# A change to a kernel

A Trainium2 kernel in raw Bass. Each change is traced through the code before it is run; then its result is given, and at the end why.

## The inputs

From the reference program:

~~~python
kernel_name = 'mk_prb_d4_jaxref_r8_e63c30'
~~~

The reference program's inputs, by name, type and shape:

~~~text
L0_attn_x: float32 [4, 1024, 128]
L0_attn_W: float32 [128, 128]
L0_attn_bias: float32 [128]
L0_ffn_W_r: float32 [128, 128]
L0_ffn_W_k: float32 [128, 128]
L0_ffn_W_v: float32 [128, 128]
L0_ffn_mu_r: float32 [128]
L0_ffn_mu_k: float32 [128]
L1_attn_qkv: float32 [128, 3, 16, 64]
L1_attn_out_w: float32 [16, 64, 128]
L1_attn_rpe_bias: float32 [16, 256]
L1_ffn_gate_w: float32 [128, 8]
L1_ffn_gate_b: float32 [8]
L1_ffn_w1: float32 [8, 128, 512]
L1_ffn_b1: float32 [8, 512]
L1_ffn_w2: float32 [8, 512, 128]
L1_ffn_b2: float32 [8, 128]
L1_ffn_ln_g: float32 [128]
L1_ffn_ln_b: float32 [128]
L2_attn_Wq: float32 [128, 128]
L2_attn_Wk: float32 [128, 128]
L2_attn_Wv: float32 [128, 128]
L2_attn_Wo: float32 [128, 128]
L2_ffn_router_w: float32 [128, 8]
L2_ffn_router_b: float32 [8]
L2_ffn_w1: float32 [8, 128, 512]
L2_ffn_b1: float32 [8, 512]
L2_ffn_w2: float32 [8, 512, 128]
L2_ffn_b2: float32 [8, 128]
L2_ffn_ow1: float32 [128, 512]
L2_ffn_ob1: float32 [512]
L2_ffn_ow2: float32 [512, 128]
L2_ffn_ob2: float32 [128]
L3_attn_conv_w: float32 [128, 1, 3]
L3_attn_maa_x: float32 [128]
L3_attn_maa_w: float32 [128]
L3_attn_maa_k: float32 [128]
L3_attn_maa_v: float32 [128]
L3_attn_maa_r: float32 [128]
L3_attn_maa_g: float32 [128]
L3_attn_maa_w1: float32 [128, 160]
L3_attn_maa_w2: float32 [5, 32, 128]
L3_attn_time_decay: float32 [128]
L3_attn_decay_w1: float32 [128, 64]
L3_attn_decay_w2: float32 [64, 128]
L3_attn_Wr: float32 [128, 128]
L3_attn_Wk: float32 [128, 128]
L3_attn_Wv: float32 [128, 128]
L3_attn_Wg: float32 [128, 128]
L3_attn_Wo: float32 [128, 128]
L3_attn_ln_w: float32 [128]
L3_attn_ln_b: float32 [128]
L3_attn_gate_w: float32 [128, 128]
L3_attn_gate_b: float32 [128]
L3_ffn_W_r: float32 [128, 128]
L3_ffn_W_k: float32 [128, 128]
L3_ffn_W_v: float32 [128, 128]
L3_ffn_mu_r: float32 [128]
L3_ffn_mu_k: float32 [128]
~~~

## The kernel

This version passes the check below. Parts that the changes do not touch are left out, as marked.

~~~python
import concourse.bass as bass
from concourse import mybir
from contextlib import ExitStack
import numpy as np
F32 = mybir.dt.float32
BF16 = mybir.dt.bfloat16
U32 = mybir.dt.uint32
I32 = mybir.dt.int32
ALU = mybir.AluOpType
ACT = mybir.ActivationFunctionType
AX = mybir.AxisListType
P = 128
B, T = 4, 1024
# ... lines 14 to 16 left out
CH = 512
# ... lines 18 to 23 left out
    def sb(self, name, shape, dt=F32):
        return self.ctx.enter_context(self.nc.sbuf_tensor(f"{self.tag}_{name}", shape, dt))
    def ps(self, name, shape=(P, CH), dt=F32):
        return self.ctx.enter_context(self.nc.psum_tensor(f"{self.tag}_{name}", list(shape), dt))
    def sem(self, name):
        s = self.nc.alloc_semaphore(f"{self.tag}_{name}")
        self.sems.append(s)
        return s
# ... lines 32 to 35 left out
def load_columns(sp, sem, dst, src, lo=0, hi=None):
    hi = hi or src.shape[1]
    cuts = list(range(lo, hi, 2048)) + [hi]
# ... lines 39 to 42 left out
    ph = Phase(nc, "init")
    loaded, made = ph.sem("loaded"), ph.sem("made")
    small_in, blank, scanned, filled, cut = (ph.sem(n) for n in ("smallin", "blank", "scanned", "filled", "cut"))
    K = P - 1
    H, S = 16, 256
# ... lines 48 to 84 left out
            dve.tensor_tensor_scan(t1[:, K:K + S], G["WA"][0:H, rpe[0]:rpe[0] + S], zero[:, 0:S], 0.0, ALU.add,
                                   ALU.add).then_inc(scanned, 1)
            dve.tensor_scalar(t2, dist, G["WA"][0:H, slopes[0]:slopes[0] + 1], None, ALU.mult).then_inc(cut, 1)
# ... lines 88 to 107 left out
    ph = Phase(nc, tag)
    X, XNT = G["X"], G["XNT"]
    stats = ph.sb("stats", [P, NT, 6])
    mean, half, sq, m2, var, sd, rstd = (ph.sb(n, [P, NT]) for n in ("mean", "half", "sq", "m2", "var", "sd", "rstd"))
# ... lines 112 to 146 left out
            def scaled(h):
                dve.wait_ge(rstd_done, h + 1)
                for c in range(h * H // CT, (h + 1) * H // CT):
                    for n in range(c * CT, (c + 1) * CT):
                        ins = scale(dve, n)
                    ins.then_inc(xn_dve, 1)
# ... lines 153 to 186 left out
    ph = Phase(nc, tag)
# ... lines 188 to 190 left out
    dx, xr, xk, sig, kr, k2, prod, delta = (ph.sb(n, [P, 2, CH]) for n in ("dx", "xr", "xk", "sig", "kr", "k2", "prod", "delta"))
# ... lines 192 to 199 left out
    dx_done, mixed, rk_done, sig_done, relu_done, k2_done, v_done, prod_done, delta_done, tr_done, x_done, wc_psum, wc_done = (
        ph.sem(n) for n in names)
# ... lines 202 to 206 left out
            def mix(c):
                s = c % 2
                dve.tensor_tensor(dx[:, s, :], tokens(c, 1), tokens(c, 0), ALU.subtract).then_inc(dx_done, 1)
                if c >= 2:
                    dve.wait_ge(rk_done, c - 1)
                dve.wait_ge(dx_done, c + 1)
                dve.scalar_tensor_tensor(xr[:, s, :], dx[:, s, :], mu_r, tokens(c, 0), ALU.mult, ALU.add)
                dve.scalar_tensor_tensor(xk[:, s, :], dx[:, s, :], mu_k, tokens(c, 0), ALU.mult, ALU.add).then_inc(mixed, 1)
# ... lines 215 to 227 left out
            def add(c):
                dve.wait_ge(tr_done, c + 1)
                rows = X[:, c * CT:(c + 1) * CT, :]
                dve.tensor_tensor(rows, rows, pst[c % NV][:, :].rearrange("p (k d) -> p k d", k=CT), ALU.add).then_inc(x_done, 1)
# ... lines 232 to 300 left out
def attention(nc, G, tag, wq_all, wk_all, wv_all, wo_all, tab, scale, w1, w2, trips, sp_extra, pool_extra, join=None):
    ph = Phase(nc, tag)
# ... lines 303 to 330 left out
    pA, pC = ([ph.ps(f"{n}{h}") for h in range(2)] for n in "AC")
    pair = ph.ps("B", (P, HG, CH))
# ... lines 333 to 336 left out
    pP = ph.ps("P")
# ... lines 338 to 341 left out
    t_ps, t_sb_a, t_sb_d, pv_ps, o_sb, y_ps, x_sb = (
        ph.sem(n) for n in ("tps", "tsba", "tsbd", "pvps", "osb", "yps", "xsb"))
# ... lines 344 to 717 left out
            def add(bank, p, j, hook):
                if p < 0:
                    return
                if join:
                    join["settled"](dve, hook)
                dve.wait_ge(y_ps, p * 2 + j + 1)
                b = p % B
                xv = groups(X[:, b * TT:(b + 1) * TT, :].rearrange("p (g k) d -> p g (k d)", g=4), j)
                dve.tensor_tensor(xv, xv, bank[:, :].rearrange("p (g t) -> p g t", g=2), ALU.add).then_inc(x_sb, 1)
# ... lines 727 to 765 left out
    ph = Phase(nc, "a2")
# ... lines 767 to 772 left out
    NS = 3
    mix = G["XR"][:, :, :].rearrange("p a b -> p (a b)").rearrange("p (i t c) -> p i t c", i=IT, t=TT)
# ... lines 775 to 809 left out
    e_ps, e_sb, weighed, o_sb, r_inv = (ph.sem(n) for n in ("eps", "esb", "weighed", "osb", "rinvs"))
# ... lines 811 to 814 left out
        half, first_n, without = (0, 0, OUT1) if n < MAXIMA else (1, MAXIMA, OUT0)
# ... lines 816 to 831 left out
    ring = {}
    def take(*use):
        ring[use] = len(ring)
    def take_pair(it, pair):
        for half in range(2):
# ... lines 837 to 1090 left out
    ph = Phase(nc, "a2o")
    X = G["X"]
    mix = G["XR"][:, :, :].rearrange("p a b -> p (a b)").rearrange("p (i t c) -> p i t c", i=4 * B, t=TT)
    rows = ph.sb("rows", [P, 2, CT, 4, 32])
    mT = ph.sb("mT", [P, 2, CH])
    pT = [ph.ps(f"T{i}") for i in range(2)]
    pY = [ph.ps(f"Y{i}") for i in range(2)]
    r_sb, t_ps, t_sb, y_ps, y_sb = (ph.sem(n) for n in ("rsb", "tps", "tsb", "yps", "ysb"))
# ... lines 1099 to 1146 left out
    ph = Phase(nc, "f1r")
    XNT, XR = G["XNT"], G["XR"]
    E, W, TL = 8, R["width"], R["tiles"]
# ... lines 1150 to 1152 left out
    io, lgt, mx, both, cum, tot, run, pos = (ph.sb(n, wide) for n in ("io", "lgt", "mx", "both", "cum", "tot", "run", "pos"))
# ... lines 1154 to 1160 left out
    count, first = ph.sb("count", [P, E]), ph.sb("first", [P, E])
# ... lines 1162 to 1165 left out
    pL, pC, pD, pE = (ph.ps(n) for n in ("L", "C", "D", "E"))
    const, own, bias_sb, bias_ps, lg_ps, both_sb, cnt_ps, dif_sb, ex_sb = (
        ph.sem(n) for n in ("const", "own", "biassb", "biasps", "lgps", "bothsb", "cntps", "difsb", "exsb"))
    ends_sb, ends_ps, past_sb, eid_ps, rows_out = (
        ph.sem(n) for n in ("endssb", "endsps", "pastsb", "eidps", "rowsout"))
# ... lines 1171 to 1275 left out
    ph = Phase(nc, "f1t")
    FC, NW = 4, 3
    W, TL = R["width"], R["tiles"]
# ... lines 1279 to 1288 left out
    pY = [ph.ps(f"Y{i}", (P, P)) for i in range(2)]
# ... lines 1290 to 1292 left out
    w_ok, b_ok, x_ps, x_sb, up, gelu, down, sum_sb, y_sb, spread_ps, spread_sb = (
        ph.sem(n) for n in ("wok", "bok", "xps", "xsb", "up", "gelu", "down", "sumsb", "ysb", "spreadps", "spreadsb"))
# ... lines 1295 to 1396 left out
def routing(nc, G, layer):
    W, TL = P + 1, 2 * NT + 8
    def sb(name, shape, dt):
        return layer.enter_context(nc.sbuf_tensor("f1" + name, shape, dt))
# ... lines 1401 to 1403 left out
    R["rows"] = nc.dram_tensor("f1_rows", [N, P], F32).ap()
# ... lines 1405 to 1407 left out
    R["ring_in"] = [nc.alloc_semaphore(f"f1_ringin{n}") for n in range(3)]
    R["sent"] = [nc.alloc_semaphore(f"f1_sent{n}") for n in range(3)]
    return R
def dispatch(R):
    ring, ring_in, sent = R["ring"], R["ring_in"], R["sent"]
# ... lines 1413 to 1425 left out
def collect(G, R, wts, join):
    def fetch(sp):
        G["in2_n"] = load_columns(sp, G["in2"], G["WB"], wts[1])
        join["load"](sp)
    def gather(pool, k):
        c, t = divmod(k, NT)
        place = bass.IndirectOffsetOnAxis(ap=R["slot"][:, c, t:t + 1], axis=0)
        if c == 0:
            pool.indirect_dma_start(out=R["acc"][:, t, :], out_offset=None, in_=R["outs"][:, :], in_offset=place)\
                .then_inc(R["gathered"], 16)
        else:
            if t == 0:
                pool.wait_ge(R["gathered"], 16 * NT)
            pool.indirect_dma_start(out=R["acc"][:, t, :], out_offset=None, in_=R["outs"][:, :], in_offset=place,
                                    compute_op=ALU.add).then_inc(R["joined"], 16)
    return fetch, gather
def moe_join(nc, G, rows, R, free):
# ... lines 1443 to 1450 left out
    mean, half, sq, m2, var, sd, rstd, shift = (carve(NT) for _ in range(8))
# ... lines 1452 to 1464 left out
    def vector(dve, step, x_sb, outputs):
# ... lines 1466 to 1491 left out
        if 0 <= pair < PAIRS and part == 2:
            xv = X[:, 2 * pair:2 * pair + 2, :]
# ... lines 1494 to 1517 left out
def front(nc, G, rw, rb, w1, b1, w2, b2, ow1, ob1, ow2, rows, buf, ybuf, wq, wk, wv, V9, qstack, kstack, scale, R):
    ph = Phase(nc, "f2")
    X, XNT, XR = G["X"], G["XNT"], G["XR"]
    E, FC, CAP = 8, 4, 160
    SL = E * CAP
    ST = SL // P
# ... lines 1524 to 1542 left out
        ph.sb(n, [P, NT]) for n in ("eid", "rank", "valid", "inval", "spare", "slot", "scf", "gaf", "tmp"))
# ... lines 1544 to 1547 left out
    pY = [ph.ps(f"Y{i}") for i in range(2)]
# ... lines 1549 to 1552 left out
        ph.sem(n) for n in ("biassb", "biasps", "lgps", "own", "onehot", "cntps", "slots"))
    o_up, o_relu, o_down, o_sum, o_add = (ph.sem(n) for n in ("oup", "orelu", "odown", "osum", "oadd"))
    v_ps, v_sb, j_ps, j_high, j_rest, j_mid, j_low = (
        ph.sem(n) for n in ("vps", "vsb", "jps", "jhigh", "jrest", "jmid", "jlow"))
    parts_out = [ph.sem(f"partsout{n}") for n in range(NP)]
    bt_ps, bt_sb, up, act_up, dve_up, down, act_down, yt_ps, yt_sb = (
        ph.sem(n) for n in ("btps", "btsb", "up", "actup", "dveup", "down", "actdown", "ytps", "ytsb"))
    SR = qstack.shape[1]
# ... lines 1561 to 1563 left out
    groups = [list(range(k, min(k + CT, ST))) for k in range(0, ST, CT)]
# ... lines 1565 to 1568 left out
    with nc.Block() as block:
        @block.sync
        def _(sp):
# ... lines 1572 to 1576 left out
            for j in range(1, JOBS, 2):
                b, s, _, place = job(j)
                stack = (qstack, kstack)[s]
                for a in range(3):
                    sp.wait_ge((j_high, j_mid, j_low)[a], j + 1)
                    for n, pair in enumerate(PAIRS):
                        if pair[s] == a:
                            dst = bass.AP(stack.tensor, (b * 16 * SR + n * 8) * T, [[SR * T, 16], [T, 8], [1, T]])
# ... lines 1585 to 1610 left out
        def _(pe):
# ... lines 1612 to 1702 left out
            def turn(n):
                group = groups[n]
# ... lines 1705 to 1725 left out
        def _(act):
# ... lines 1727 to 1738 left out
            def high(j):
                b, s, half, place = job(j)
# ... lines 1741 to 1743 left out
                act.activation(parts[:, place, 0, half * CH:(half + 1) * CH], pS[j % 2][:, :], ACT.Copy,
                               scale=(scale, 1.0)[s]).then_inc(j_high, 1)
# ... lines 1746 to 1770 left out
        def _(dve):
# ... lines 1772 to 1789 left out
            def split(j):
                b, s, half, place = job(j)
                cols = slice(half * CH, (half + 1) * CH)
# ... lines 1793 to 1871 left out
def wkv(nc, G, tag, w, mixer, spare, out):
    ph = Phase(nc, tag)
    X, XNT = G["X"], G["XNT"]
    HK = 8
    GN_EPS = 1e-5 * 64
    NS = B * HK
    spare = list(spare)
    def tile(name, pair=False):
# ... lines 1880 to 1892 stand in the diff
    pC = [ph.ps(f"C{i}") for i in range(2)]
    mw_r, mw_k, mw_v, mu_r, mu_k = mixer
    EARLY = 4
    SLOT = (0, 1, 2, 0, 0, 1, 2, 0)
    LAST_IN = (None, None, None, 0, 3, 1, 2, 4)
# ... lines 1898 to 1904 stand in the diff
        ph.sem(n) for n in ("ldx", "lmixed", "lrk", "lrelu", "lk2", "lsig", "lv", "ldelta", "ltr", "lx"))
    stored = ph.sem("stored")
# ... lines 1907 to 1934 stand in the diff
        return XNT[:, b, by + h * CH:by + (h + 1) * CH]
    with nc.Block() as block:
        @block.sync
        def _(sp):
            def store(c, n):
                sp.dma_start(rows_out[:, c * CT:(c + n) * CT, :], X[:, c * CT:(c + n) * CT, :]).then_inc(stored, 16)
            sp.wait_ge(l_x, EARLY)
            for b in range(2):
                sp.wait_ge(emptied["out"], 2 * b + 2)
# ... lines 1944 to 1949 left out
            sp.wait_ge(emptied["out"], 7)
            sp.wait_ge(l_x, 7)
            store(6, 1)
            sp.wait_ge(emptied["out"], 8)
            sp.wait_ge(l_x, 8)
            store(7, 1)
# ... lines 1956 to 2008 stand in the diff
                elif kind == "var":
                    pe.wait_ge(emptied["cen"], count)
                    ins = pe.matmul(out[:, :], w["mean8"], sq[:, cut], start=True, stop=True)
                else:
                    pe.wait_ge(gn_sb, b + 1)
                    for t in range(CT):
# ... lines 2015 to 2020 stand in the diff
                    pe.wait_ge(xv_sb, 2 * b + 2)
                if n >= 2:
                    pe.wait_ge(scanned, n - 1)
                else:
                    pe.wait_ge(l_x, EARLY)
                for cut in cuts:
                    ins = pe.matmul(pV[n % 2][:, cut], w["Wv8"][:, v * P:(v + 1) * P], xv[b % 2][:, cut], start=True, stop=True)
# ... lines 2028 to 2046 stand in the diff
                if LAST_IN[c] is not None:
                    pe.wait_ge(l_x, LAST_IN[c] + 1)
                if c >= EARLY:
                    pe.wait_ge(scanned, NS)
# ... lines 2051 to 2056 left out
            def turn(c):
                s = SLOT[c]
                pe.wait_ge(l_delta, c + 1)
                for t in range(CT):
# ... lines 2061 to 2090 stand in the diff
                for v in range(HK):
# ... lines 2092 to 2109 stand in the diff
            turn(4)
# ... lines 2111 to 2117 stand in the diff
        @block.scalar
# ... lines 2119 to 2137 stand in the diff
                        ins = act.copy(k[s][:, cut], src[:, :])
                    elif kind == "r":
                        ins = act.copy(r[s][:, cut], src[:, :])
                    elif kind == "g":
                        ins = act.activation(g[s][:, cut], src[:, :], ACT.Silu)
                    elif kind == "cen":
                        act.copy(yc[:, cut], src[:, :]).then_inc(yc_sb, 1)
                        ins = act.activation(sq[:, cut], src[:, :], ACT.Square)
                    else:
                        ins = act.activation(rs[:, cut], src[:, :], ACT.Ln, bias=eps[:, 0:1])
                    ins.then_inc(emptied[kind], 1)
            def decay(b):
                act.wait_ge(emptied["d2"], 2 * b + 2)
                act.activation(dec[b % 2][:, :], dec[b % 2][:, :], ACT.Exp, scale=-1.0).then_inc(dec_sb, 1)
            def deviation(b):
                act.wait_ge(emptied["var"], 2 * b + 2)
                act.activation(rs[:, :], rs[:, :], ACT.Exp, scale=-0.5).then_inc(rs_sb, 1)
            def shape(b):
                act.wait_ge(g1_sb, b + 1)
                act.activation(sq[:, :], yc[:, :], ACT.Identity, bias=w["ln_b"], scale=w["ln_w"]).then_inc(g2_sb, 1)
            def chunk(c):
                s = SLOT[c]
                act.wait_ge(l_rk, c + 1)
                if c == EARLY:
                    act.wait_ge(sum_sb, NS)
                act.activation(mkr[s], low[s], ACT.Relu).then_inc(l_relu, 1)
# ... lines 2164 to 2170 stand in the diff
            chunk(0)
            evacuate("t5a", 0)
            evacuate("t5b", 0)
            chunk(1)
            evacuate("gate", 0)
            chunk(2)
            evacuate("d1", 0)
# ... lines 2178 to 2206 stand in the diff
            evacuate("var", B - 1)
            deviation(B - 1)
# ... lines 2209 to 2212 left out
        def _(dve):
            def begin(b):
# ... lines 2215 to 2241 stand in the diff
                dve.wait_ge(rs_sb, b + 1)
                dve.wait_ge(yc_sb, 2 * b + 2)
                dve.tensor_tensor(yc[:, :], yc[:, :], rs[:, :], ALU.mult).then_inc(g1_sb, 1)
            def final(b):
                dve.wait_ge(g2_sb, b + 1)
                dve.wait_ge(emptied["g"], 2 * b + 2)
                dve.tensor_tensor(yg[:, :], sq[:, :], g[b % 2][:, :], ALU.mult).then_inc(gn_sb, 1)
# ... lines 2249 to 2256 left out
            dve.tensor_scalar(less[:, :], w["conv_w"][:, 1:2], -1.0, None, ALU.add).then_inc(consts, 1)
# ... lines 2258 to 2265 left out
            def weighed(c):
                s = SLOT[c]
                dve.wait_ge(l_v, c + 1)
                dve.wait_ge(l_sig, c + 1)
                if LAST_IN[c] is not None:
                    dve.wait_ge(l_tr, LAST_IN[c] + 1)
                dve.tensor_tensor(mdelta[s], msig[s], low[s], ALU.mult).then_inc(l_delta, 1)
            def collect(c):
                rows = X[:, c * CT:(c + 1) * CT, :]
                dve.wait_ge(l_tr, c + 1)
                if c == EARLY:
                    dve.wait_ge(emptied["out"], 2 * B - 2)
                dve.tensor_tensor(rows, rows, high[SLOT[c]].rearrange("p (k d) -> p k d", k=CT), ALU.add).then_inc(l_x, 1)
            dve.wait_ge(consts, 3)
            interpolate(0)
# ... lines 2281 to 2299 stand in the diff
                for v in range(HK):
                    n, s = b * HK + v, v % 2
                    dve.wait_ge(v_ps, n + 1)
                    if v == 0:
# ... lines 2304 to 2327 stand in the diff
            interpolate(5)
            interpolate(6)
            weighed(4)
            interpolate(7)
            collect(4)
            weighed(5)
# ... lines 2334 to 2344 left out
def pack(inputs):
    a = {k: np.asarray(v) for k, v in inputs.items()}
    cols, at = [[], [], []], {}
    def put(name, m, part=0):
        m = np.asarray(m)
        if m.shape[0] < P:
            m = np.concatenate([m, np.zeros((P - m.shape[0], m.shape[1]), m.dtype)], 0)
        at[name] = (part, sum(c.shape[1] for c in cols[part]), m.shape[1])
        cols[part].append(m)
# ... lines 2354 to 2373 left out
    put("rb", a["L2_ffn_router_b"].reshape(8, 1), 1)
    put("x1", a["L2_ffn_w1"].transpose(1, 0, 2).reshape(P, 4096), 1)
    put("xb1", a["L2_ffn_b1"].reshape(32, P).T, 1)
    put("x2", a["L2_ffn_w2"].reshape(32, P, P).transpose(1, 0, 2).reshape(P, 4096), 1)
    put("xb2", a["L2_ffn_b2"].T, 1)
    put("ow1", a["L2_ffn_ow1"], 1)
# ... lines 2380 to 2398 stand in the diff
    with ExitStack() as ctx:
        def sb(name, shape, dt=F32):
            return ctx.enter_context(nc.sbuf_tensor(name, shape, dt))
        G = dict(X=sb("X", [P, NT, P]), XNT=sb("XNT", [P, B, TP]), XR=sb("XR", [P, NT, P]),
                 WA=sb("WA", [P, max(wts[0].shape[1], wts[2].shape[1])]), ident=sb("ident", [P, P]),
                 tri=sb("tri", [P, P]), ones=sb("ones", [P, P]), eps=sb("eps", [P, 1]), x_dram=x)
# ... lines 2405 to 2407 left out
        def w(name, rows=P):
            part, lo, n = at[name]
            return (G["WA"], G["WB"], G["WA"])[part][0:rows, lo:lo + n]
        tab1 = nc.dram_tensor("tab1", [16, P - 1 + T], F32).ap()
        qstack = nc.dram_tensor("qstack", [B * 16, 54, T], BF16).ap()
        kstack = nc.dram_tensor("kstack", [B * 16, 54, T], BF16).ap()
# ... lines 2414 to 2434 left out
        if "2" in stages:
            buf = nc.dram_tensor("slots", [8 * 160 + N, P], F32).ap()
            ybuf = nc.dram_tensor("slot_out", [8 * 160 + 1, P], F32).ap()
            with nc.sbuf_tensor("V9", [P, 4 * B, 4, TT, 9], F32) as V9, nc.sbuf_tensor("f2place", [P, NT], U32) as place:
# ... lines 2439 to 2445 left out
        layernorm(nc, G, "n3", lambda sp: sp.wait_ge(in3, load_columns(sp, in3, G["WA"], wts[2])))
        if "3" in stages:
# ... lines 2448 to 2454 stand in the diff
            spare += [rows[:, lo:lo + T] for lo in range(0, NT * P, T)]
            wkv(nc, G, "a3", aw, tuple(w("L3" + n) for n in ("W_r", "W_k", "W_v", "mu_r", "mu_k")), spare, out)
# ... lines 2457 to 2468 left out
~~~

## The check

Each version is built for the chip and then run in the instruction-level simulator with its race detector on. The run must end, and the outputs must be finite and agree with the reference within bounds. A version can fail by a data race, a semaphore race, a deadlock, NaN or inf, wrong values, a read of memory that it has not written, or a refusal by the build. The simulator fills memory that was never written with NaN and refuses most reads of bytes that still belong to an earlier tile.

## Change 1, to the kernel above

~~~diff
--- before.py
+++ after.py
@@ -1880,13 +1880,14 @@
         if pair:
             return [tile(f"{name}{i}") for i in range(2)]
         return spare.pop() if spare else ph.sb(name, [P, T])
-    r, k, dec, g, gate, xv = (tile(n, True) for n in ("r", "k", "dec", "g", "gate", "xv"))
-    ca, dx, x5, t5a, xw, xk, xr, xg = (tile(n) for n in ("ca", "dx", "x5", "t5a", "xw", "xk", "xr", "xg"))
+    r, k, dec, g, gate, xv, dx = (tile(n, True) for n in ("r", "k", "dec", "g", "gate", "xv", "dx"))
+    ca, cc, x5, t5a, xw, xk, xr, xg = (tile(n) for n in ("ca", "cc", "x5", "t5a", "xw", "xk", "xr", "xg"))
     yg, yc, sq, rs = (tile(n) for n in ("yg", "yc", "sq", "rs"))
-    Sf, Sr = (tile(n, True) for n in ("Sf", "Sr"))
-    Ss = tile("Ss")
+    Sf = tile("Sf", True)
+    NR = 4
+    Sr = [tile(f"Sr{i}") for i in range(NR)]
     Sb = ph.sb("Sb", [P, 2, T + 1])
-    t5b, td = ph.sb("t5b", [32, T]), ph.sb("td", [64, T])
+    t5b, td = ph.sb("t5b", [64, CH]), ph.sb("td", [P, CH])
     eps, centre, less = ph.sb("geps", [P, 1]), ph.sb("centre", [P, P]), ph.sb("less", [P, 1])
     pV = kv = [ph.ps(f"V{i}", (P, T)) for i in range(2)]
     pY = ph.ps("Y", (P, T))
@@ -1898,7 +1899,7 @@
     mdx, mxr, mxk = (ph.sb(n, [P, 3, CH]) for n in ("mdx", "mxr", "mxk"))
     mkr = [Sf[0][:, 0:CH], Sf[0][:, CH:T], Sf[1][:, 0:CH]]
     mdelta = [Sr[0][:, 0:CH], Sr[0][:, CH:T], Sr[1][:, 0:CH]]
-    msig = [Sf[1][:, CH:T], Sr[1][:, CH:T], Ss[:, 0:CH]]
+    msig = [Sf[1][:, CH:T], Sr[1][:, CH:T], Sr[2][:, 0:CH]]
     low = [t[:, 0:CH] for t in (*pV, pY)]
     high = [t[:, CH:T] for t in (*pV, pY)]
     l_dx, l_mixed, l_rk, l_relu, l_k2, l_sig, l_v, l_delta, l_tr, l_x = (
@@ -1907,28 +1908,36 @@
     rows_out = out.rearrange("(n p) d -> p n d", p=P)
     consts, ca_sb, x5_sb, dec_sb, xv_sb, rs_sb, g1_sb, g2_sb, gn_sb, yg_sb = (
         ph.sem(n) for n in ("consts", "casb", "x5sb", "decsb", "xvsb", "rssb", "g1sb", "g2sb", "gnsb", "ygsb"))
-    dx1, dx2, xv1, ln_sb, de_sb, yc_sb = (ph.sem(n) for n in ("dx1", "dx2", "xv1", "lnsb", "desb", "ycsb"))
+    dx1, dx2, xm_sb, yc_sb = (ph.sem(n) for n in ("dx1", "dx2", "xmsb", "ycsb"))
     v_ps, kv_ps, scanned, sum_sb, sr_sb, y_ps, c_ps = (
         ph.sem(n) for n in ("vps", "kvps", "scanned", "sumsb", "srsb", "yps", "cps"))
     KINDS = ("t5a", "t5b", "gate", "m_w", "m_k", "d1", "m_v", "d2", "m_r", "k", "m_g", "r", "g", "cen", "var", "out")
     emptied = {kind: ph.sem("e" + kind.replace("_", "")) for kind in KINDS}
     cuts = (slice(0, CH), slice(CH, T))
     mixed = dict(w=xw, k=xk, r=xr, g=xg)
-    FIRST = ("t5a", "t5b", "gate", "m_w", "m_k", "d1", "m_v", "d2", "m_r", "k", "m_g", "r", "g")
-    NEXT = {0: ("t5a", "t5b", "gate"), 1: ("m_w",), 2: ("d1", "m_k"), 3: ("d2", "m_v"), 4: ("k", "m_r"), 5: ("r", "m_g"), 6: ("g",)}
-    LAST = {0: ("cen",), 1: ("var",), 6: ("out",)}
+    NEXT = {0: ((("t5a", 0),), (("t5a", 1),), (("t5b", 0),)),
+            1: ((("gate", 0),), (("gate", 1),), (("m_w", 0), ("m_v", 0))),
+            2: ((("m_w", 1), ("m_v", 1)),),
+            3: ((("d1", 0),), (("m_k", 0), ("m_r", 0))),
+            4: ((("d2", 0), ("d2", 1)), (("m_k", 1), ("m_r", 1))),
+            5: ((("k", 0),), (("k", 1),), (("m_g", 0), ("m_g", 1))),
+            6: ((("r", 0),), (("r", 1),)),
+            7: ((("g", 0),), (("g", 1),))}
+    LAST = {2: ((("cen", 0),), (("cen", 1),)), 3: ((("var", 0),), (("var", 1),)), 7: ((("out", 0),), (("out", 1),))}
     def products(b, v):
-        after = [(kind, b + 1) for kind in NEXT.get(v, ()) if b + 1 < B]
-        front = [(kind, b - 1) for kind in LAST.get(v, ()) if b]
-        return after + front if v == 6 else front + after
-    ring = [(kind, 0, h) for kind in FIRST for h in range(2)]
+        after = [tuple((kind, b + 1, h) for kind, h in group) for group in NEXT[v]] if b + 1 < B else []
+        front = [tuple((kind, b - 1, h) for kind, h in group) for group in LAST.get(v, ())] if b else []
+        return after + front if v == 7 else front + after
+    ring = [(kind, 0, h) for v in range(HK) for group in NEXT[v] for kind, h in group]
     for b in range(B):
         for v in range(HK):
-            ring += [(kind, c, h) for kind, c in products(b, v) for h in range(2)]
+            ring += [key for group in products(b, v) for key in group]
     ring += [(kind, B - 1, h) for kind in ("cen", "var", "out") for h in range(2)]
     place = {key: n for n, key in enumerate(ring)}
     def bank(kind, b, h):
         return pC[place[kind, b, h] % 2]
+    def count_of(kind, b, h):
+        return b + 1 if kind in ("t5b", "d1") else 2 * b + h + 1
     def tokens(c, by):
         return XNT[:, c // 2, by + c % 2 * CH:by + (c % 2 + 1) * CH]
     def shifted(b, h, by):
@@ -1956,53 +1965,89 @@
             sp.wait_ge(stored, 16 * 6)
         @block.gpsimd
         def _(pool):
+            def conv(b, h):
+                cut, n = cuts[h], 2 * b + h + 1
+                pool.wait_ge(ca_sb, n)
+                pool.tensor_tensor(dx[b % 2][:, cut], dx[b % 2][:, cut], ca[:, cut], ALU.add).then_inc(dx1, 1)
+                pool.wait_ge(dx1, n)
+                pool.tensor_tensor(dx[b % 2][:, cut], dx[b % 2][:, cut], cc[:, cut], ALU.add).then_inc(dx2, 1)
+            def begin(b):
+                for h in range(2):
+                    cut, n = cuts[h], 2 * b + h + 1
+                    pool.wait_ge(xm_sb, n - 2)
+                    pool.tensor_tensor(x5[:, cut], x5[:, cut], shifted(b, h, 1), ALU.add).then_inc(x5_sb, 1)
+            def add_x(b):
+                for h in range(2):
+                    cut, n = cuts[h], 2 * b + h + 1
+                    pool.wait_ge(emptied["m_v"], n)
+                    pool.tensor_tensor(xv[b % 2][:, cut], xv[b % 2][:, cut], shifted(b, h, 1), ALU.add).then_inc(xv_sb, 1)
+            def scaled(b):
+                pool.wait_ge(rs_sb, b + 1)
+                pool.wait_ge(yc_sb, 2 * b + 2)
+                pool.tensor_tensor(yc[:, :], yc[:, :], rs[:, :], ALU.mult).then_inc(g1_sb, 1)
+            def final(b):
+                pool.wait_ge(g2_sb, b + 1)
+                pool.wait_ge(emptied["g"], 2 * b + 2)
+                pool.tensor_tensor(yg[:, :], sq[:, :], g[b % 2][:, :], ALU.mult).then_inc(gn_sb, 1)
             pool.memset(eps[:, :], GN_EPS)
             pool.memset(Sb[:, :, T:T + 1], 0.0).then_inc(consts, 1)
+            pool.wait_ge(l_mixed, EARLY)
+            conv(1, 0)
+            conv(1, 1)
+            begin(1)
             for b in range(B):
                 for v in range(HK):
-                    n, s = b * HK + v, v % 2
+                    n, s, q = b * HK + v, v % 2, v % NR
                     if v == 0:
                         pool.wait_ge(emptied["r"], 2 * b + 2)
-                    if n >= 2:
-                        pool.wait_ge(y_ps, n - 1)
+                    if n >= NR:
+                        pool.wait_ge(y_ps, (n - NR) // 2 + 1)
                     pool.wait_ge(scanned, n + 1)
-                    if n:
-                        pool.wait_ge(sr_sb, n)
-                    pool.tensor_tensor(Ss[:, :], Sf[s][:, :], Sb[:, s, 1:T + 1], ALU.add).then_inc(sum_sb, 1)
+                    pool.tensor_tensor(Sr[q][:, :], Sf[s][:, :], Sb[:, s, 1:T + 1], ALU.add).then_inc(sum_sb, 1)
                     pool.wait_ge(sum_sb, n + 1)
-                    pool.tensor_tensor(Sr[s][:, :], Ss[:, :], r[b % 2][:, :], ALU.mult).then_inc(sr_sb, 1)
+                    pool.tensor_tensor(Sr[q][:, :], Sr[q][:, :], r[b % 2][:, :], ALU.mult).then_inc(sr_sb, 1)
+                    if v in (0, 1) and b + 2 < B:
+                        conv(b + 2, v)
+                    if v == 2 and b + 1 < B:
+                        add_x(b + 1)
+                    if v == 3 and b:
+                        scaled(b - 1)
+                    if v == 4 and b + 2 < B:
+                        begin(b + 2)
+                    if v == 5 and b:
+                        final(b - 1)
         @block.tensor
         def _(pe):
-            def product(kind, b, h):
+            def free(kind, b, h):
                 n = place[kind, b, h]
-                out, cut, count = pC[n % 2], cuts[h], 2 * b + h + 1
                 if n >= 2:
                     before = ring[n - 2]
-                    pe.wait_ge(emptied[before[0]], 2 * before[1] + before[2] + 1)
-                if kind in ("t5a", "t5b", "gate"):
+                    pe.wait_ge(emptied[before[0]], count_of(*before))
+            def product(kind, b, h):
+                out, cut, count = bank(kind, b, h), cuts[h], 2 * b + h + 1
+                free(kind, b, h)
+                if kind == "t5a":
                     pe.wait_ge(x5_sb, count)
-                    if kind == "t5a":
-                        ins = pe.matmul(out[:, :], w["maa_w1"][:, 0:P], x5[:, cut], start=True, stop=True)
-                    elif kind == "t5b":
-                        ins = pe.matmul(out[0:32, :], w["maa_w1"][:, P:P + 32], x5[:, cut], start=True, stop=True)
-                    else:
-                        ins = pe.matmul(out[:, :], w["gate_w"], dx[:, cut], start=True, stop=True)
-                elif kind == "m_g":
-                    pe.wait_ge(emptied["t5b"], count)
-                    ins = pe.matmul(out[:, :], w["maa_w2e"], t5b[:, cut], start=True, stop=True)
-                elif kind in ("m_w", "m_k", "m_v", "m_r"):
-                    f = "wkvr".index(kind[2])
-                    pe.wait_ge(emptied["t5a"], count)
-                    ins = pe.matmul(out[:, :], w["maa_w2"][:, f * P:(f + 1) * P], t5a[:, cut], start=True, stop=True)
-                elif kind == "d2":
-                    pe.wait_ge(emptied["d1"], count)
-                    ins = pe.matmul(out[:, :], w["decay_w2"][0:64, :], td[:, cut], start=True, stop=True)
-                elif kind in ("d1", "k", "r", "g"):
-                    name, weights, rows = {"d1": ("w", "decay_w1", 64), "k": ("k", "Wk", P), "r": ("r", "Wr", P),
-                                           "g": ("g", "Wg", P)}[kind]
-                    pe.wait_ge(emptied["m_" + name], count)
-                    pe.matmul(out[0:rows, :], w[weights], shifted(b, h, 1), start=True, stop=False)
-                    ins = pe.matmul(out[0:rows, :], w[weights], mixed[name][:, cut], start=False, stop=True)
+                    ins = pe.matmul(out[:, :], w["maa_w1"][:, 0:P], x5[:, cut], start=True, stop=True)
+                elif kind == "t5b":
+                    pe.wait_ge(x5_sb, 2 * b + 2)
+                    for half in range(2):
+                        ins = pe.matmul(out[32 * half:32 * half + 32, :], w["maa_w1"][:, P:P + 32], x5[:, cuts[half]],
+                                        start=True, stop=True)
+                elif kind == "gate":
+                    pe.wait_ge(dx2, count)
+                    ins = pe.matmul(out[:, :], w["gate_w"], dx[b % 2][:, cut], start=True, stop=True)
+                elif kind == "d1":
+                    pe.wait_ge(emptied["m_w"], 2 * b + 2)
+                    for half in range(2):
+                        pe.matmul(out[64 * half:64 * half + 64, :], w["decay_w1"], shifted(b, half, 1), start=True, stop=False)
+                    for half in range(2):
+                        ins = pe.matmul(out[64 * half:64 * half + 64, :], w["decay_w1"], xw[:, cuts[half]], start=False,
+                                        stop=True)
+                elif kind in ("k", "r", "g"):
+                    pe.wait_ge(emptied["m_" + kind], count)
+                    pe.matmul(out[:, :], w["W" + kind], shifted(b, h, 1), start=True, stop=False)
+                    ins = pe.matmul(out[:, :], w["W" + kind], mixed[kind][:, cut], start=False, stop=True)
                 elif kind == "cen":
                     pe.wait_ge(yg_sb, b + 1)
                     ins = pe.matmul(out[:, :], centre[:, :], yg[:, cut], start=True, stop=True)
@@ -2015,6 +2060,30 @@
                         lo = h * CH + t * P
                         ins = pe.matmul(out[:, t * P:(t + 1) * P], yg[:, lo:lo + P], w["Wo"], start=True, stop=True)
                 ins.then_inc(c_ps, 1)
+            def side_by_side(group):
+                for key in group:
+                    free(*key)
+                for kind, b, h in group:
+                    out, cut = bank(kind, b, h), cuts[h]
+                    if kind == "d2":
+                        pe.wait_ge(emptied["d1"], b + 1)
+                        rows = slice(64 * h, 64 * h + 64)
+                        pe.matmul(out[:, :], w["decay_w2"][rows, :], td[rows, :], start=True, stop=True).then_inc(c_ps, 1)
+                    elif kind == "m_g":
+                        pe.wait_ge(emptied["t5b"], b + 1)
+                        rows = slice(32 * h, 32 * h + 32)
+                        pe.matmul(out[:, :], w["maa_w2e"][rows, :], t5b[rows, :], start=True, stop=True).then_inc(c_ps, 1)
+                    else:
+                        pe.wait_ge(emptied["t5a"], 2 * b + h + 1)
+                        f = "wkvr".index(kind[2])
+                        rows = slice(32 * f, 32 * f + 32)
+                        pe.matmul(out[:, :], w["maa_w2"][rows, :], t5a[rows, cut], start=True, stop=True).then_inc(c_ps, 1)
+            def step(groups):
+                for group in groups:
+                    if len(group) == 1:
+                        product(*group[0])
+                    else:
+                        side_by_side(group)
             def values(n):
                 b, v = divmod(n, HK)
                 if v == 0:
@@ -2028,19 +2097,20 @@
                 ins.then_inc(v_ps, 1)
             def add(n):
                 b, v = divmod(n, HK)
-                pe.wait_ge(sr_sb, n + 1)
+                pe.wait_ge(sr_sb, n + 2)
                 if v == 0:
                     if b:
                         pe.wait_ge(yg_sb, b)
                     else:
                         pe.wait_ge(l_x, 3)
                 for cut in cuts:
-                    ins = pe.matmul(pY[:, cut], w["pick"][:, v * P:(v + 1) * P], Sr[v % 2][:, cut], start=(v == 0),
-                                    stop=(v == HK - 1), skip_group_check=True)
+                    for u in (v, v + 1):
+                        cols, sub = 32 * (u % 2 + 2 * (u // 4)), u // 2 % 2
+                        ins = pe.matmul(pY[cols:cols + 32, cut], w["pick"][:, 32 * sub:32 * sub + 32], Sr[u % NR][:, cut],
+                                        start=(sub == 0), stop=(sub == 1), skip_group_check=True)
                 ins.then_inc(y_ps, 1)
-            def both(kind, b):
-                for h in range(2):
-                    product(kind, b, h)
+            def early(v):
+                step([tuple((kind, 0, h) for kind, h in group) for group in NEXT[v]])
             def first(c):
                 s = SLOT[c]
                 pe.wait_ge(l_mixed, c + 1)
@@ -2061,30 +2131,25 @@
                     ins = pe.transpose(high[s][:, t * P:(t + 1) * P], mdelta[s][:, t * P:(t + 1) * P], G["ident"][:, :])
                 ins.then_inc(l_tr, 1)
             first(0)
-            both("t5a", 0)
+            early(0)
             first(1)
-            both("t5b", 0)
             second(0)
-            both("gate", 0)
-            both("m_w", 0)
+            early(1)
             first(2)
-            both("m_k", 0)
+            early(2)
             turn(0)
             second(1)
-            both("d1", 0)
-            both("m_v", 0)
+            early(3)
             turn(1)
             second(2)
-            both("d2", 0)
+            early(4)
             first(3)
-            both("m_r", 0)
             turn(2)
-            both("k", 0)
+            early(5)
             second(3)
-            both("m_g", 0)
+            early(6)
             turn(3)
-            both("r", 0)
-            both("g", 0)
+            early(7)
             pe.wait_ge(consts, 3)
             values(0)
             for b in range(B):
@@ -2092,18 +2157,16 @@
                     n = b * HK + v
                     if n + 1 < NS:
                         values(n + 1)
-                    if v == 0 and b:
-                        add(n - 1)
-                    for kind, c in products(b, v):
-                        for h in range(2):
-                            product(kind, c, h)
-                    if v:
-                        add(n - 1)
-            add(NS - 1)
-            both("cen", B - 1)
+                    step(products(b, v))
+                    if n and v % 2 == 0:
+                        add(n - 2)
+            add(NS - 2)
+            product("cen", B - 1, 0)
+            product("cen", B - 1, 1)
             first(4)
             first(5)
-            both("var", B - 1)
+            product("var", B - 1, 0)
+            product("var", B - 1, 1)
             second(4)
             first(6)
             second(5)
@@ -2111,7 +2174,8 @@
             first(7)
             second(6)
             turn(5)
-            both("out", B - 1)
+            product("out", B - 1, 0)
+            product("out", B - 1, 1)
             turn(6)
             second(7)
             turn(7)
@@ -2119,19 +2183,32 @@
         def _(act):
             def begin(b):
                 for h in range(2):
-                    act.activation(ca[:, cuts[h]], shifted(b, h, 0), ACT.Identity, scale=w["conv_w"][:, 0:1]).then_inc(ca_sb, 1)
+                    cut = cuts[h]
+                    if b == 0:
+                        act.activation(ca[:, cut], shifted(b, h, 0), ACT.Identity, scale=w["conv_w"][:, 0:1]).then_inc(ca_sb, 1)
+                    else:
+                        act.wait_ge(dx2, 2 * b - 1 + h)
+                        if b >= 2:
+                            act.wait_ge(emptied["m_g"], 2 * b - 3 + h)
+                        act.activation(ca[:, cut], shifted(b, h, 0), ACT.Identity, scale=w["conv_w"][:, 0:1])
+                        act.activation(cc[:, cut], shifted(b, h, 2), ACT.Identity, scale=w["conv_w"][:, 2:3])
+                        act.activation(dx[b % 2][:, cut], shifted(b, h, 1), ACT.Identity, scale=less[:, 0:1]).then_inc(ca_sb, 1)
+            def weigh_dx(b):
+                for h in range(2):
+                    act.wait_ge(dx2, 2 * b + h + 1)
+                    act.activation(x5[:, cuts[h]], dx[b % 2][:, cuts[h]], ACT.Identity, scale=w["maa_x"]).then_inc(xm_sb, 1)
             def evacuate(kind, b):
-                for h in range(2):
+                for h in range(1 if kind in ("t5b", "d1") else 2):
                     src, cut, s = bank(kind, b, h), cuts[h], b % 2
                     act.wait_ge(c_ps, place[kind, b, h] + 1)
                     if kind == "t5a":
                         ins = act.activation(t5a[:, cut], src[:, :], ACT.Tanh)
                     elif kind == "t5b":
-                        ins = act.activation(t5b[:, cut], src[0:32, :], ACT.Tanh)
+                        ins = act.activation(t5b[:, :], src[0:64, :], ACT.Tanh)
                     elif kind == "gate":
                         ins = act.activation(gate[s][:, cut], src[:, :], ACT.Sigmoid, bias=w["gate_b"])
                     elif kind == "d1":
-                        ins = act.activation(td[:, cut], src[0:64, :], ACT.Tanh)
+                        ins = act.activation(td[:, :], src[:, :], ACT.Tanh)
                     elif kind == "d2":
                         ins = act.activation(dec[s][:, cut], src[:, :], ACT.Exp, bias=w["time_decay"])
                     elif kind == "k":
@@ -2164,7 +2241,7 @@
                 act.wait_ge(l_relu, c + 1)
                 act.activation(mkr[s], mkr[s], ACT.Square).then_inc(l_k2, 1)
                 if c == EARLY + 1:
-                    act.wait_ge(y_ps, NS)
+                    act.wait_ge(y_ps, NS // 2)
                 act.activation(msig[s], high[s], ACT.Sigmoid).then_inc(l_sig, 1)
             act.wait_ge(consts, 3)
             begin(0)
@@ -2178,29 +2255,34 @@
             evacuate("d2", 0)
             decay(0)
             chunk(3)
+            begin(1)
             evacuate("k", 0)
             evacuate("r", 0)
             evacuate("g", 0)
+            weigh_dx(1)
             for b in range(B):
-                if b + 1 < B:
-                    begin(b + 1)
-                if b:
-                    evacuate("cen", b - 1)
+                if b + 2 < B:
+                    begin(b + 2)
                 if b + 1 < B:
                     for kind in ("t5a", "t5b", "gate"):
                         evacuate(kind, b + 1)
                 if b:
+                    evacuate("cen", b - 1)
                     evacuate("var", b - 1)
                     deviation(b - 1)
                 if b + 1 < B:
                     evacuate("d1", b + 1)
+                    evacuate("d2", b + 1)
+                    decay(b + 1)
+                if b + 2 < B:
+                    weigh_dx(b + 2)
+                if b + 1 < B:
+                    evacuate("k", b + 1)
                 if b:
                     shape(b - 1)
                 if b + 1 < B:
-                    evacuate("d2", b + 1)
-                    decay(b + 1)
-                    for kind in ("k", "r", "g"):
-                        evacuate(kind, b + 1)
+                    evacuate("r", b + 1)
+                    evacuate("g", b + 1)
             evacuate("cen", B - 1)
             chunk(4)
             chunk(5)
@@ -2215,27 +2297,26 @@
                 for h in range(2):
                     cut, n = cuts[h], 2 * b + h + 1
                     dve.wait_ge(ca_sb, n)
-                    dve.scalar_tensor_tensor(dx[:, cut], shifted(b, h, 1), less[:, 0:1], ca[:, cut], ALU.mult,
+                    dve.scalar_tensor_tensor(dx[0][:, cut], shifted(b, h, 1), less[:, 0:1], ca[:, cut], ALU.mult,
                                              ALU.add).then_inc(dx1, 1)
                     dve.wait_ge(dx1, n)
-                    dve.scalar_tensor_tensor(dx[:, cut], shifted(b, h, 2), w["conv_w"][:, 2:3], dx[:, cut], ALU.mult,
+                    dve.scalar_tensor_tensor(dx[0][:, cut], shifted(b, h, 2), w["conv_w"][:, 2:3], dx[0][:, cut], ALU.mult,
                                              ALU.add).then_inc(dx2, 1)
                     dve.wait_ge(dx2, n)
-                    dve.scalar_tensor_tensor(x5[:, cut], dx[:, cut], w["maa_x"], shifted(b, h, 1), ALU.mult,
+                    dve.scalar_tensor_tensor(x5[:, cut], dx[0][:, cut], w["maa_x"], shifted(b, h, 1), ALU.mult,
                                              ALU.add).then_inc(x5_sb, 1)
-            def mix(name, b):
-                kind = "m_" + name
-                for h in range(2):
-                    cut, n = cuts[h], 2 * b + h + 1
-                    dst = xv[b % 2] if name == "v" else mixed[name]
-                    dve.wait_ge(c_ps, place[kind, b, h] + 1)
-                    dve.scalar_tensor_tensor(dst[:, cut], bank(kind, b, h)[:, :], w["maa_" + name], dx[:, cut], ALU.add,
-                                             ALU.mult).then_inc(emptied[kind], 1)
-                    if name == "v":
-                        dve.wait_ge(emptied[kind], n)
-                        dve.tensor_tensor(dst[:, cut], dst[:, cut], shifted(b, h, 1), ALU.add).then_inc(xv_sb, 1)
+            def mix(name, b, h):
+                kind, cut = "m_" + name, cuts[h]
+                dst = xv[b % 2] if name == "v" else mixed[name]
+                dve.wait_ge(c_ps, place[kind, b, h] + 1)
+                dve.scalar_tensor_tensor(dst[:, cut], bank(kind, b, h)[:, :], w["maa_" + name], dx[b % 2][:, cut], ALU.add,
+                                         ALU.mult).then_inc(emptied[kind], 1)
+            def add_x(b, h):
+                dst, cut = xv[b % 2], cuts[h]
+                dve.wait_ge(emptied["m_v"], 2 * b + h + 1)
+                dve.tensor_tensor(dst[:, cut], dst[:, cut], shifted(b, h, 1), ALU.add).then_inc(xv_sb, 1)
             def gated(b):
-                dve.wait_ge(y_ps, (b + 1) * HK)
+                dve.wait_ge(y_ps, (b + 1) * HK // 2)
                 dve.wait_ge(emptied["gate"], 2 * b + 2)
                 dve.tensor_tensor(yg[:, :], pY[:, :], gate[b % 2][:, :], ALU.mult).then_inc(yg_sb, 1)
             def scaled(b):
@@ -2281,19 +2362,26 @@
             begin(0)
             interpolate(1)
             interpolate(2)
-            mix("w", 0)
+            mix("w", 0, 0)
+            mix("v", 0, 0)
             weighed(0)
-            mix("k", 0)
-            weighed(1)
+            mix("w", 0, 1)
+            mix("v", 0, 1)
             collect(0)
             interpolate(3)
-            mix("v", 0)
+            weighed(1)
+            mix("k", 0, 0)
+            mix("r", 0, 0)
+            add_x(0, 0)
+            add_x(0, 1)
+            collect(1)
             weighed(2)
-            collect(1)
-            mix("r", 0)
+            mix("k", 0, 1)
+            mix("r", 0, 1)
             collect(2)
+            mix("g", 0, 0)
+            mix("g", 0, 1)
             weighed(3)
-            mix("g", 0)
             collect(3)
             dve.wait_ge(l_x, EARLY)
             for b in range(B):
@@ -2304,24 +2392,25 @@
                         dve.wait_ge(emptied["k"], 2 * b + 2)
                         dve.wait_ge(dec_sb, b + 1)
                     dve.tensor_tensor(kv[s][:, :], pV[s][:, :], k[b % 2][:, :], ALU.mult).then_inc(kv_ps, 1)
+                    if b and v == 1:
+                        gated(b - 1)
                     if n >= 2:
                         dve.wait_ge(sum_sb, n - 1)
                     dve.wait_ge(kv_ps, n + 1)
                     dve.tensor_tensor_scan(Sf[s][:, :], dec[b % 2][:, :], kv[s][:, :], 0.0, ALU.mult, ALU.add)
                     dve.tensor_tensor_scan(Sb[:, s, T - 1::-1], kv[s][:, ::-1], dec[b % 2][:, ::-1], 0.0,
                                            ALU.add, ALU.mult).then_inc(scanned, 1)
-                    if v == 0:
-                        if b:
-                            gated(b - 1)
-                        if b + 1 < B:
-                            begin(b + 1)
-                    if b and v == 2:
-                        scaled(b - 1)
-                    if b and v == 3:
-                        final(b - 1)
-                    if 1 <= v <= 5 and b + 1 < B:
-                        mix("wkvrg"[v - 1], b + 1)
-                    if b and v == 6:
+                    if b + 1 < B:
+                        if v in (1, 2):
+                            mix("w", b + 1, v - 1)
+                            mix("v", b + 1, v - 1)
+                        if v in (3, 4):
+                            mix("k", b + 1, v - 3)
+                            mix("r", b + 1, v - 3)
+                        if v == 5:
+                            mix("g", b + 1, 0)
+                            mix("g", b + 1, 1)
+                    if b and v == 7:
                         output(b - 1)
             gated(B - 1)
             interpolate(4)
@@ -2380,19 +2469,28 @@
     put("ob1", a["L2_ffn_ob1"].reshape(4, P).T, 1)
     put("ow2", a["L2_ffn_ow2"].reshape(4, P, P).transpose(1, 0, 2).reshape(P, 512), 1)
     put("Aconv_w", a["L3_attn_conv_w"].reshape(P, 3), 2)
-    for name in ("maa_x", "maa_w", "maa_k", "maa_v", "maa_r", "maa_g", "time_decay", "ln_w", "ln_b", "gate_b"):
+    for name in ("maa_x", "maa_w", "maa_k", "maa_v", "maa_r", "maa_g", "time_decay"):
         put("A" + name, a["L3_attn_" + name].reshape(P, 1), 2)
+    order = [0] * P
+    for h in range(16):
+        for v in range(8):
+            order[32 * (v % 2 + 2 * (v // 4)) + 16 * (v // 2 % 2) + h] = 8 * h + v
+    for name in ("ln_w", "ln_b", "gate_b"):
+        put("A" + name, a["L3_attn_" + name][order].reshape(P, 1), 2)
     put("Amaa_w1", a["L3_attn_maa_w1"], 2)
     w2 = a["L3_attn_maa_w2"]
-    put("Amaa_w2", np.concatenate([np.concatenate([w2[f] if g == f else np.zeros_like(w2[f]) for g in range(4)], 0)
-                                   for f in range(4)], 1), 2)
-    put("Amaa_w2e", w2[4], 2)
-    for name in ("decay_w1", "decay_w2", "Wr", "Wk", "Wg", "Wo", "gate_w"):
+    put("Amaa_w2", w2[0:4].reshape(P, P), 2)
+    put("Amaa_w2e", np.concatenate([w2[4], w2[4]], 0), 2)
+    for name in ("decay_w1", "Wr", "Wk"):
         put("A" + name, a["L3_attn_" + name], 2)
+    put("Adecay_w2", np.concatenate([a["L3_attn_decay_w2"]] * 2, 0), 2)
+    for name in ("Wg", "gate_w"):
+        put("A" + name, a["L3_attn_" + name][:, order], 2)
+    put("AWo", a["L3_attn_Wo"][order], 2)
     put("AWv8", np.repeat(a["L3_attn_Wv"].reshape(P, 16, 8).transpose(0, 2, 1), 8, axis=2).reshape(P, 1024), 2)
-    put("Amean8", np.kron(np.eye(16), np.full((8, 8), 1 / 8)).astype(np.float32), 2)
-    put("Apick", np.concatenate([np.kron(np.eye(16), np.ones((8, 1)) * (np.arange(8) == v)[None]) for v in range(8)],
-                                1).astype(np.float32), 2)
+    put("Amean8", np.kron(np.eye(16), np.full((8, 8), 1 / 8)).astype(np.float32)[order][:, order], 2)
+    heads = np.kron(np.eye(16), np.ones((8, 1))).astype(np.float32)
+    put("Apick", np.concatenate([heads, np.zeros_like(heads), np.zeros_like(heads), heads], 1), 2)
     rows = np.stack([a["L1_ffn_ln_g"], a["L1_ffn_ln_b"], a["L2_ffn_ob2"]])
     return [np.ascontiguousarray(np.concatenate(c, 1)) for c in cols] + [np.ascontiguousarray(rows)], at
 def build(nc, x, wts, rows, out, at, stages="0f1g23h"):
@@ -2448,7 +2546,7 @@
             names = ("conv_w maa_x maa_w maa_k maa_v maa_r maa_g time_decay ln_w ln_b gate_b maa_w1 maa_w2 decay_w1 decay_w2 "
                      "Wr Wk Wg Wo gate_w Wv8 mean8 pick").split()
             aw = {n: w("A" + n) for n in names}
-            aw["maa_w2e"] = w("Amaa_w2e", 32)
+            aw["maa_w2e"] = w("Amaa_w2e", 64)
             free = wts[2].shape[1]
             spare = [G["WA"][:, lo:lo + T] for lo in range(free, G["WA"].shape[1] - T + 1, T)]
             rows = G["XR"][:, :, :].rearrange("p n d -> p (n d)")
~~~

### Trace

1. Hunks in order.
 - Tiles: `dx` becomes a pair; `cc` is new; `Sr` becomes four tiles; `Ss` goes; `t5b` is [64, CH] and `td` is [P, CH].
 - `msig[2]` moves to `Sr[2]`.
 - Semaphores: `xm_sb` is added; `ln_sb`, `de_sb` and `xv1` go.
 - `NEXT`/`LAST` now list groups of (kind, half); `ring` and `count_of` follow them.
 - Pool gains `conv`, `begin`, `add_x`, `scaled` and `final`.
 - PE: `side_by_side` uses row tiles, `t5b`/`d1` use column tiles, `add` works on pairs of `u`.
 - ACT: a new `begin`, plus `weigh_dx` and a reordered loop.
 - DVE: `mix` per half, `gated` moved to v == 1, `output` to v == 7.
 - `pack`: channel permutation `order`, a smaller `maa_w2`, `pick` and doubled weights.

2. Does the permutation agree with `add`? For u = 0..7, `cols` is 0, 32, 0, 32, 64, 96, 64, 96 and `sub` is 0, 0, 1, 1, 0, 0, 1, 1. `pick[:, 0:32]` is heads|zeros and `pick[:, 32:64]` is zeros|heads, so row 32*(v%2+2*(v//4))+16*sub+h holds channel 8h+v. That is exactly `order`. Columns of `Wg` and `gate_w`, rows of `Wo`, both axes of `mean8`, and `ln_w`, `ln_b`, `gate_b` are all permuted. `centre` is made in lines left out. The values agree.

3. Written bits. In pY each quadrant starts with sub 0 and accumulates with sub 1. The Trainium skill's PSUM page makes the zero region bank × written quadrants, so quadrant 32 does not disturb quadrant 0. `d1` opens rows 0..63 and 64..127 of one bank in separate quadrants, which is also sound. `side_by_side` puts each row tile in a different bank, because ring neighbours alternate between the pC banks.

4. Ring counting. `t5b` and `d1` have one key each, one `then_inc(c_ps, 1)` each, and one emptying each. `count_of` gives b+1 for them. `early(v)` issues in ring order. The counts close.

5. Sr ring. Pool at n = 4 waits y_ps >= 1 (pair 0,1); at n = 31 it waits y_ps >= 14, the pair 26,27, whose 27 used slot 3. `add(0)` waits sr_sb 2 and `add(30)` waits 32. `chunk(5)` waits y_ps 16 = NS//2. It closes.

6. Semaphores now incremented by two engines: dx1, dx2, x5_sb, xv_sb. DVE gives 1 and 2. Pool first waits `l_mixed` 4, which DVE raises in `interpolate(3)`, after `begin(0)`. Pool's `add_x(1)` follows scanned 3, after DVE's `add_x(0, 1)`. Both are ordered.

7. Is dx reused safely? ACT `begin(2)` waits dx2 >= 3+h and m_g >= 1+h before writing dx[0]. The gate(0) matmul that reads dx[0] was covered by ACT's `evacuate("gate", 0)`. x5 is rewritten by `weigh_dx(b + 2)` after the evacuations of t5a and t5b of b+1. This closes too.

8. The gate pair is next. `evacuate("gate", b + 1)` writes `gate[(b+1)%2]`, the same tile that `gated(b - 1)` reads. Take b = 1: ACT writes gate[0] for batch 2, and DVE reads gate[0] for batch 0.
 - Reader: DVE at n = 9, after `kv` and before the scan, runs `gated(0)`, waiting y_ps >= 4 and emptied["gate"] >= 2. Then comes `tensor_tensor(yg, pY, gate[0])`.
 - Writer: ACT in its b = 1 trip does `begin(3)` (waits dx2 5,6 and m_g 3,4), t5a(2), t5b(2), then gate(2), waiting only c_ps >= place+1.
 - What releases c_ps? PE at n = 8 does `values(9)`, products t5a(2,0), t5a(2,1), t5b(2), then `add(6)`, which raises y_ps to 4. At n = 9, `values(10)` waits scanned 9, i.e. scan index 8, which DVE finishes before the `kv` of n = 9 and so before `gated(0)`. Then gate(2,0) waits dx2 >= 5 (Pool `conv(2, 0)`, run in batch 0) and the emptying of t5a(2,1).

9. Does any other edge carry `gated(0)` to that write? yg_sb is waited only in `add(8)` (PE n = 10) and in cen(0) (`products(1, 2)`), both after the gate products. ACT's own `evacuate("cen", 0)` stands after the gate evacuation. `begin` for x5 is now on Pool in the preceding batch (v == 4 of b = 0), so x5_sb does not carry DVE's progress. In the earlier version DVE's `gated(b - 1)` came just before DVE's `begin(b + 1)`, and x5_sb ordered the gate product behind it. That edge is gone. The read and the write are unordered, and near in time: `add(6)` releases `gated(0)`, while PE goes on to one `values` and gate(2,0). Batch b = 2 repeats this with gate[1].

10. The other moved readers. `final(b - 1)` is on Pool after sr of v = 5 and reads g[(b-1)%2]. `evacuate("g", b + 1)` writes that tile after the PE product at v = 7. PE's latest Pool evidence by then is sr_sb >= 8b+6 in `add(8b+4)`, raised before `final`; scanned 8b+7 needs only sum_sb 8b+5. gn_sb is waited in `out`, placed after g in `products(b, 7)`. This is a second unordered pair.

11. yc, rs and sq: `shape` waits g1_sb, and the next cen needs yg_sb, which follows `output` and hence gn_sb. These are ordered. yg: `gated(b)` follows `output(b-1)` on DVE. Ordered.

12. Deadlock: `gated(0)` needs `add(6)`, which needs sr_sb 8 and t5a/t5b of batch 2, all from work issued before DVE n = 9. Nothing circles. Space grows by three 4 KiB tiles, less 4 KiB from t5b/td, and the weights shrink by more than 5 KiB; the total cannot be formed from the printed lines.

13. Weighing. Layout, counts and accumulation hold. The first fault met is at the start of batch 1, between DVE's read of gate[0] in `gated(0)` and ACT's sigmoid write for batch 2, with g later. Both lack an ordering edge on any schedule, so the race detector should report them before values are compared. Forecast: a data race.

Verdict before the run: it fails with a data race (chance of passing: 6 in 100).

### Result

The version failed with a data race.

~~~text
RaceCondition: Single-core race (core 0)
WRITE(WA) without proper synchronization with prior op READ(WA) which is DVE instruction #3914, but this WRITE is only synchronized with DVE instructions through #3912.
Prior Instruction I-35846 : DVE TensorTensor wait:S[a3_egate]>=2 out=[dt.float32@a3_yg_set:[[1024, 128], [1, 1024]]] in=[dt.float32@a3_Y_set:[[1024, 128], [1, 1024]], dt.float32@WA_set+7983:[[13229, 128], [1, 1024]]] op=AluOpType.mult  update:S[a3_ygsb]++1
Current Instruction I-35551 : ACT Activation wait:S[a3_cps]>=52 out=[dt.float32@WA_set+7983:[[13229, 128], [1, 512]]] in=[dt.float32@a3_C1_set:[[512, 128], [1, 512]], dt.float32@WA_set+398:[[13229, 128], [1, 1]], 1, 0] func=ActivationFunctionType.Sigmoid  update:S[a3_egate]++1
~~~

## Trying a fix

Steps 8 and 9 found the reported pair: DVE #3914, I-35846, is `gated(0)` reading `gate[0]` at WA+7983, and I-35551, waiting only `a3_cps` 52, is ACT's sigmoid for gate(2,0), covered through DVE #3912. Step 10's `g` pair needs the same cure: ACT must wait on each reader's semaphore.

~~~diff
--- before.py
+++ after.py
@@ -2199,4 +2199,8 @@
                     act.activation(x5[:, cuts[h]], dx[b % 2][:, cuts[h]], ACT.Identity, scale=w["maa_x"]).then_inc(xm_sb, 1)
             def evacuate(kind, b):
+                if kind == "gate" and b >= 2:
+                    act.wait_ge(yg_sb, b - 1)
+                if kind == "g" and b >= 2:
+                    act.wait_ge(gn_sb, b - 1)
                 for h in range(1 if kind in ("t5b", "d1") else 2):
                     src, cut, s = bank(kind, b, h), cuts[h], b % 2
~~~

For batch 2 the waits count `gated(0)` and `final(0)`; for batch 3, `gated(1)` and `final(1)`. The new risk is a deadlock. `gated(0)` needs `add(6)`, issued before the gate products, and `final(0)` needs `shape(0)`, which ACT issues before `evacuate("g", 2)`, so neither wait closes a circle. No space is added. The other tiles trace as ordered, though `output` and the last batch's tail rest on left-out lines, where a hidden fault could remain. Chance of passing: 85 in 100.

The patched version passed the check.

The pass confirms that with both waits no race is left that the check sees; the patched version was not run on a chip. The patch cures the fault; what ACT gives up is sigmoid and Silu starts ahead of `gated` and `final`. "ACT must wait on each reader's semaphore" is too strong: waits in PE's `product`, ahead of the gate and g matmuls, would also order the writes.

## Why change 1 failed

The deciding rule is the message's: a write needs synchronization with the earlier read. In the passing kernel DVE ran `gated(b - 1)` before `begin(b + 1)`, and the gate product waited `x5_sb`, which carried the read. Pool's `final` on g falls under the same rule. The Trainium skill's overview calls engines independent unless a semaphore stands between them, so a chip could gate batch 0 with batch 2's values; not run.

The trace in hindsight. Steps 8 and 9 decided it, and their finding holds. Step 6's list of semaphores with two incrementing engines is short. Pool calls `scaled` and `final` only up to batch B - 2, while `out` of batch B - 1 waits `gn_sb` B, so the `scaled` and `final` kept on DVE likely give the last count of `g1_sb` and `gn_sb` (those calls would be in lines left out). Pool's counts come before its `sr_sb` 32, which `gated(B - 1)` needs through `y_ps` 16, so these two are ordered if the calls follow it. Step 10's second pair on g is also in the printed code, though no message shows it; the patched version orders it with the `gn_sb` wait. Step 2 left `centre` open, and step 6 relied on `interpolate`, whose body is left out. The pass of the patched version, with layout, `pick` and the four-slot Sr unchanged, settles those and step 12's space sum for the simulator.

To carry over. When work moves from one engine to another, list each reused tile that the work reads, or whose overwrite was ordered through that work's semaphore, and find the wait that now carries the last reader's progress to the next writer.
